# A change to a kernel

A Trainium2 kernel in raw Bass. Each change is traced through the code before it is run; then its result is given, and at the end why.

## The inputs

From the reference program:

~~~python
kernel_name = 'mk_decoder_postln_d1_seqx_r8_991e30'
~~~

The reference program's inputs, by name, type and shape:

~~~text
x: float32 [64, 128, 128]
ctx_768: float32 [64, 77, 96]
mask_BxS2_bf1: bool [64, 77]
L0_attn_W_qkv: float32 [128, 384]
L0_attn_b_qkv: float32 [384]
L0_attn_W_proj: float32 [128, 128]
L0_attn_b_proj: float32 [128]
L0_xattn_Wq: float32 [128, 128]
L0_xattn_Wk: float32 [96, 128]
L0_xattn_Wv: float32 [96, 128]
L0_xattn_Wo: float32 [128, 128]
L0_ffn_phi_w: float32 [2048, 128]
L0_ffn_phi_b: float32 [2048]
L0_ffn_expert_w: float32 [64, 128, 128]
L0_ffn_expert_b: float32 [64, 128]
~~~

## The kernel

This version passes the check below. Parts that the changes do not touch are left out, as marked.

~~~python
from contextlib import ExitStack
import numpy as np
import concourse.bass as bass
from concourse import mybir
ALU = mybir.AluOpType
ACT = mybir.ActivationFunctionType
X = mybir.AxisListType.X
F32 = mybir.dt.float32
F32R = mybir.dt.float32r
F16 = mybir.dt.float16
BF16 = mybir.dt.bfloat16
U8 = mybir.dt.uint8
B, S, D = 64, 128, 128
TOKENS = B * S
J, JP, CD = 77, 78, 96
HEADS, HD = 16, 8
SCALE = float(HD) ** -0.5
EXPERTS, SLOTS = 64, 32
NP = EXPERTS * SLOTS
MADE = SLOTS // 2
EPS = 1e-5
# ... lines 22 to 33 stand in the diff
    def __init__(self, i, c):
        self.known = isinstance(i, int)
        self.par = c % 2
        self.half = i + c // 2
        self.n = i * 2 + c
    def __sub__(self, s):
        return Item(self.half, self.par - s)
    def __add__(self, s):
        return Item(self.half, self.par + s)
    def within(self, n):
        return not self.known or 0 <= self.n < n
    def after(self, per, c):
        return self.n * per + c
    def turn(self, per, c):
        return self.half * per + c
def steps(eng, n, lag, step, ahead=0, unroll=4):
    lo = (lag + 3) // 2
    hi = lo + (n - ahead - 2 * lo) // unroll * (unroll // 2)
    for k in range(2 * lo):
        step(Item(k // 2, k % 2))
    with eng.Fori(0, (hi - lo) // (unroll // 2)) as i:
        for c in range(unroll):
            step(Item(i * (unroll // 2) + lo, c))
    for k in range(2 * hi, n + lag):
        step(Item(k // 2, k % 2))
def reach(eng, sem, value):
    if not isinstance(value, int) or value > 0:
        eng.wait_ge(sem, value)
class Store:
    def __init__(self, nc, ctx, stage):
        self.nc, self.ctx, self.stage = nc, ctx, stage
    def sb(self, name, shape, dt=F32):
        return self.ctx.enter_context(self.nc.sbuf_tensor(f"{self.stage}_{name}", shape, dt))
    def ps(self, name, shape, dt=F32):
        return self.ctx.enter_context(self.nc.psum_tensor(f"{self.stage}_{name}", shape, dt))
    def sem(self, name):
        return self.ctx.enter_context(self.nc.semaphore(f"{self.stage}_{name}"))
def setup(nc, io, w):
    with ExitStack() as ctx:
        st = Store(nc, ctx, "setup")
# ... lines 74 to 76 left out
        bproj = st.sb("bproj", [1, 128])
        brep = st.sb("brep", [128, 2, 128])
        ones = st.sb("ones", [128, 128])
# ... lines 80 to 87 stand in the diff
        cross_loads = [(w.xq, io["xq"]), (w.xk, io["xk"]), (w.xv, io["xv"]), (w.xo, io["xo"])]
        @block.sync
# ... lines 90 to 99 stand in the diff
                act.dma_start(dst[:], src).then_inc(cross_loaded, 16)
            act.wait_ge(rep, 1)
            act.activation(warm[:], ones[:, 0:1], ACT.Exp)
# ... lines 103 to 112 stand in the diff
                dve.tensor_scalar(brep[:, n, :], ones[:], bqkv[:, c:c + 1], None, ALU.mult).then_inc(rep, 1)
            dve.tensor_copy(w.ident16[:], w.ident)
            dve.tensor_scalar(w.neg_ident[:], w.ident, -1.0, None, ALU.mult)
            dve.wait_ge(cross_loaded, 16 * len(cross_loads))
            dve.tensor_scalar(w.xqs[:], w.xq[:], SCALE, None, ALU.mult)
            dve.wait_ge(folded, 1)
# ... lines 119 to 123 left out
            dve.tensor_copy(w.b2[:], pb[:, 128:256]).then_inc(evac, 1)
        @block.tensor
        def _(pe):
# ... lines 127 to 135 left out
def attention(nc, io, w):
    GB = 4
    GROUPS = B // GB
    x_in = io["x"].rearrange("(q b s) d -> q s b d", q=4, s=S)
    with ExitStack() as ctx:
        st = Store(nc, ctx, "attn")
# ... lines 142 to 148 left out
        mx = st.sb("mx", [128, GB])
        nb = [st.sb(f"nb{i}", [128, GB]) for i in range(2)]
        pr = [st.sb(f"pr{i}", [128, 512]) for i in range(2)]
        sums = [st.sb(f"sums{i}", [128, GB]) for i in range(2)]
        pT = [st.sb(f"pT{i}", [128, 512]) for i in range(2)]
        rinv = st.sb("rinv", [128, GB])
        y = [st.sb(f"y{i}", [128, GB, 128]) for i in range(2)]
        stats = st.sb("stats", [128, GB, 6])
        mv = [st.sb(f"mv{i}", [128, GB, 2]) for i in range(2)]
        veps = st.sb("veps", [128, GB])
        rstd = [st.sb(f"rstd{i}", [128, GB]) for i in range(2)]
        shift = [st.sb(f"shift{i}", [128, GB]) for i in range(2)]
        psU, psS, psT, psX = (st.ps(n, [128, 512]) for n in ("U", "S", "T", "X"))
        psO = [st.ps(f"O{i}", [128, 512]) for i in range(2)]
        psV = st.ps("V", [128, 2, 512])
        V = psV[:, :, 0:258].rearrange("p i (b e) -> p i b e", b=2)
        xT_loaded = [st.sem("xT_loaded0"), st.sem("xT_loaded1")]
        x_loaded = [st.sem(f"x_loaded{q}") for q in range(4)]
        (u_made, v_made, s_made, uT_ready, v_ready, rb_ready, a_ready, f_ready, p_ready, pT_made, pT_ready,
         o_made, mv_ready, rstd_ready, shift_ready, x1_ready, x1T_made, x1T_kept, low_ready, band_done, f2_done,
         mx_done, y_chain, pool_chain) = (
            st.sem(n) for n in ("u_made", "v_made", "s_made", "uT_ready", "v_ready", "rb_ready", "a_ready",
# ... lines 171 to 176 stand in the diff
        def groups(k, lag):
            return [k - lag] if 0 <= k - lag < GROUPS else []
        STEPS = range(GROUPS + 5)
        @block.gpsimd
        def _(pool):
# ... lines 182 to 184 left out
            for k in STEPS:
                for g in groups(k, 1):
                    pool.wait_ge(band_done, 3 * g + 1)
                    pool.tensor_tensor(band[4][:], band[1][:], band[2][:], ALU.add).then_inc(low_ready, 1)
                for g in groups(k, 3):
                    pool.wait_ge(mv_ready, g + 1)
                    pool.tensor_tensor(veps[:], mv[g % 2][:, :, 1], w.eps[:, 0:GB], ALU.add).then_inc(pool_chain, 1)
                    pool.wait_ge(pool_chain, g + 1)
                    reach(pool, x1_ready, g - 1)
                    pool.tensor_tensor(rstd[g % 2][:], veps[:], w.neg_half[:, 0:GB], ALU.pow).then_inc(rstd_ready, 1)
        @block.sync
        def _(sync):
# ... lines 197 to 202 stand in the diff
                for g in groups(k, 0):
                    pe.wait_ge(xT_loaded[g % 2], 16 * (g // 2 + 1))
                    reach(pe, uT_ready, g)
# ... lines 206 to 211 left out
                    ins.then_inc(v_made, 1)
# ... lines 213 to 242 left out
        def _(act):
            for k in STEPS:
# ... lines 245 to 269 left out
                for g in groups(k, 1):
# ... lines 271 to 273 left out
                    for b in range(GB):
                        c = slice(b * 128, (b + 1) * 128)
                        ins = act.activation(pr[g % 2][:, c], f2[g % 2][:, c], ACT.Exp, bias=nb[g % 2][:, b:b + 1],
                                             scale=0.5, accum_out=sums[g % 2][:, b:b + 1])
# ... lines 278 to 288 stand in the diff
                    reach(dve, f_ready, g)
                    av = a[g % 2][:]
                    dve.tensor_scalar(band[0][:], av, T_095, 2.0, ALU.is_gt, ALU.add)
                    dve.tensor_scalar(band[1][:], av, T_025, -1.4, ALU.is_lt, ALU.mult)
                    dve.tensor_scalar(band[2][:], av, T_01, -0.4, ALU.is_lt, ALU.mult).then_inc(band_done, 1)
                for g in groups(k, 0):
                    dve.wait_ge(v_made, g + 1)
                    reach(dve, a_ready, g)
                    dve.tensor_scalar(rb[:].rearrange("p (i b) -> p i b", i=2), V[:, :, :, 128], w.beta[:], SCALE,
                                      ALU.add, ALU.mult).then_inc(rb_ready, 1)
# ... lines 299 to 326 left out
                for g in groups(k, 1):
# ... lines 328 to 335 left out
                    dve.tensor_tensor(f2[g % 2][:], band[5][:], av, ALU.mult).then_inc(f2_done, 1)
# ... lines 337 to 339 left out
                for g in groups(k, 3):
                    dve.wait_ge(rstd_ready, g + 1)
                    reach(dve, x1_ready, g - 1)
                    dve.scalar_tensor_tensor(out=shift[g % 2][:], in0=mv[g % 2][:, :, 0], scalar=-1.0,
                                             in1=rstd[g % 2][:], op0=ALU.mult, op1=ALU.mult).then_inc(shift_ready, 1)
                for g in groups(k, 1):
                    dve.wait_ge(mx_done, g + 1)
                    dve.tensor_scalar(nb[g % 2][:], mx[:], -0.5, None, ALU.mult).then_inc(f_ready, 1)
# ... lines 348 to 368 stand in the diff
        stats = st.sb("stats", [128, 6])
        mv = [st.sb(f"mv{i}", [128, 2]) for i in range(2)]
# ... lines 371 to 654 stand in the diff
        diff = st.sb("diff", [128, 16, 128])
        psW = st.ps("W", [128, NP])
        diff_done, w_made, wh_done = (st.sem(n) for n in ("diff_done", "w_made", "wh_done"))
# ... lines 658 to 663 left out
        def _(dve):
# ... lines 665 to 676 left out
        def _(pe):
# ... lines 678 to 683 left out
        def _(act):
# ... lines 685 to 689 left out
def gather_slots(nc, io, w, psX):
    TILES = TOKENS // 128
    UNITS = 2 * TILES
    KEEPS = 3
    with ExitStack() as ctx:
        st = Store(nc, ctx, "gather")
        mx = [st.sb(f"mx{i}", [128, 2, 16], F32R) for i in range(2)]
# ... lines 697 to 711 left out
        stored = [st.sem(f"stored{i}") for i in range(KEEPS)]
# ... lines 713 to 719 left out
        def _(sync):
# ... lines 721 to 728 left out
        def _(pe):
# ... lines 730 to 758 left out
        def _(act):
# ... lines 760 to 784 left out
        def _(dve):
# ... lines 786 to 825 left out
        st = Store(nc, ctx, "expert")
        xt = st.sb("xt", [128, 4, 512])
        stats = st.sb("stats", [128, 16, 6])
        mv = st.sb("mv", [128, 16, 2])
        veps = st.sb("veps", [128, 16])
        rstd = st.sb("rstd", [128, 16])
# ... lines 832 to 836 left out
        psT = st.ps("T", [128, 16, 128])
# ... lines 838 to 848 left out
            def statistics(c):
                dve.wait_ge(t_made, c + 1)
                for k in PARTS[c]:
                    ins = dve.bn_stats(stats[:, k, :], psT[:, k, :])
                ins.then_inc(st_done, 1)
                dve.wait_ge(st_done, c + 1)
                dve.memset(w.scratch[:], 0.0)
                for k in PARTS[c]:
                    ins = dve.bn_aggr(mv[:, k, :], stats[:, k, :])
                ins.then_inc(mv_ready, 1)
            def normalise(c):
                dve.wait_ge(rstd_ready, c + 1)
                for k in PARTS[c]:
                    ins = dve.tensor_scalar(n[:, k, :], psT[:, k, :], mv[:, k, 0:1], rstd[:, k:k + 1],
                                            ALU.subtract, ALU.mult)
                ins.then_inc(n_ready, 1)
# ... lines 865 to 940 left out
def mix_slots(nc, w, out):
    TILES = TOKENS // 128
    UNITS = 2 * TILES
    READS = 3
    with ExitStack() as ctx:
        st = Store(nc, ctx, "mix")
        read = [st.sb(f"read{i}", [128, 2, 16, 32]) for i in range(READS)]
        high = [st.sb(f"high{i}", [128, 16]) for i in range(2)]
        less = [st.sb(f"less{i}", [128, 2, 16, 32]) for i in range(2)]
        mx = [st.sb(f"mx{i}", [128, 16], F32R) for i in range(2)]
        e = [st.sb(f"e{i}", [128, 16, EXPERTS]) for i in range(2)]
        sums = [st.sb(f"sums{i}", [128, 16]) for i in range(2)]
# ... lines 953 to 956 left out
        stats = st.sb("stats", [128, 6])
        mv = [st.sb(f"mv{i}", [128, 2]) for i in range(2)]
        veps = st.sb("veps", [128, 1])
        rstd = [st.sb(f"rstd{i}", [128, 1]) for i in range(2)]
        shift = [st.sb(f"shift{i}", [128, 1]) for i in range(2)]
        res = [st.sb(f"res{i}", [128, 2, 128]) for i in range(2)]
        psL = [st.ps(f"L{i}", [128, 2, 512]) for i in range(2)]
        psT = st.ps("T", [128, 8, 128])
# ... lines 965 to 969 left out
        y_done, st_done, mv_ready, ve_done, rstd_ready, shift_ready, res_ready = (
            st.sem(n) for n in ("y_done", "st_done", "mv_ready", "ve_done", "rstd_ready", "shift_ready", "res_ready"))
        loaded = [st.sem(f"loaded{i}") for i in range(READS)]
        stored = [st.sem("stored0"), st.sem("stored1")]
# ... lines 974 to 997 left out
        def _(pe):
            for k in ORDER:
                for t in tiles(k, 0):
                    at = slice(t * 128, t * 128 + 128)
# ... lines 1002 to 1030 left out
        def _(act):
# ... lines 1032 to 1052 left out
        def _(dve):
            def invert_sums(u):
                dve.wait_ge(e_ready, u + 1)
                dve.tensor_reduce(sums[u % 2][:], e[u % 2][:], X, ALU.add).then_inc(sum_done, 1)
                dve.wait_ge(sum_done, u + 1)
                reach(dve, c_ready, u - 1)
                dve.reciprocal(rinv[u % 2][:], sums[u % 2][:]).then_inc(rinv_ready, 1)
# ... lines 1060 to 1085 left out
        def _(pool):
            def divide(u):
                pool.wait_ge(rinv_ready, u + 1)
                reach(pool, cT_made, u - 1)
                pool.tensor_tensor(cc[u % 2][:], e[u % 2][:],
                                   rinv[u % 2][:].unsqueeze(2).to_broadcast([128, 16, EXPERTS]), ALU.mult)\
                    .then_inc(c_ready, 1)
            for k in ORDER:
# ... lines 1094 to 1102 left out
                for t in tiles(k, 7):
# ... lines 1104 to 1107 left out
                    pool.tensor_tensor(rstd[t % 2][:], veps[:], w.neg_half[:, 0:1], ALU.pow).then_inc(rstd_ready, 1)
                    pool.wait_ge(rstd_ready, t + 1)
# ... lines 1110 to 1113 left out
def decoder_block(nc, io, out):
    with ExitStack() as ctx:
        st = Store(nc, ctx, "kept")
        w = Weights()
        w.xres = st.sb("xres", [128, TOKENS])
# ... lines 1119 to 1133 stand in the diff
        with ExitStack() as first:
            sf = Store(nc, first, "first")
            w.x1T = sf.sb("x1T", [128, TOKENS])
            w.m, w.w2a, w.b2 = sf.sb("m", [128, 128]), sf.sb("w2a", [128, 129]), sf.sb("b2", [128, 128])
# ... lines 1138 to 1147 stand in the diff
        w.yk = w.phi
        w.kept = nc.dram_tensor("kept_logits", (TOKENS, 2, SLOTS - MADE, 32), F32, kind="Internal").ap()
# ... lines 1150 to 1162 left out
def kernel(**inputs):
    import concourse.bacc as bacc
    from concourse.bass_utils import run_bass_kernel_spmd
    get = lambda name: np.asarray(inputs[name])
# ... lines 1167 to 1177 stand in the diff
    }
    nc = bacc.Bacc("TRN2", target_bir_lowering=False, num_devices=1)
    arrays, io = {}, {}
    for name, a in host.items():
        a = np.ascontiguousarray(a)
        arrays[f"in_{name}"] = a
        io[name] = nc.dram_tensor(f"in_{name}", a.shape, mybir.dt.from_np(a.dtype), kind="ExternalInput").ap()
# ... lines 1185 to 1188 left out
~~~

## The check

Each version is built for the chip and then run in the instruction-level simulator with its race detector on. The run must end, and the outputs must be finite and agree with the reference within bounds. A version can fail by a data race, a semaphore race, a deadlock, NaN or inf, wrong values, a read of memory that it has not written, or a refusal by the build. The simulator fills memory that was never written with NaN and refuses most reads of bytes that still belong to an earlier tile. The race detector takes semaphore waits and drains, with what follows from them, as order. Queue order serves between TensorE's matmuls and transposes, except in the row-tile case below; on another engine it does not order a compute instruction's write after an earlier compute instruction's read, whatever the distance. It also counts as data races, when nothing orders them, two engines on one PSUM bank and 32-partition quadrant, reads included; two matmuls from different row tiles of one tiling mode into one bank and quadrant; and two Pool instructions in which different Q7 cores both read or both write the same 16 partitions, the cores being counted from each operand's start partition. A wait on an engine's compute instruction covers its earlier compute instructions. Most reads of SBUF or PSUM bytes last written under another tensor's name are refused, padding included.

## Change 1, to the kernel above

~~~diff
--- before.py
+++ after.py
@@ -22,12 +22,12 @@
 FILL = float(np.uint32(0x7F7F0000).view(np.float32))
 T_01, T_025, T_085, T_095 = (float(np.float32(np.log(p / (1 - p)))) for p in (0.1, 0.25, 0.85, 0.95))
 ROWS = range(0, 128, 32)
-C_IDENT, C_HEAD, C_SEL, C_END = 0, 128, 132, 136
+C_IDENT, C_ROW, C_SEL, C_END = 0, 128, 129, 133
 def constants():
     k = np.arange(128)
     c = np.zeros((128, C_END), np.float32)
-    c[:, C_IDENT:C_HEAD] = np.eye(128)
-    c[:, C_HEAD:C_SEL] = (k[:, None] % 32) // HD == np.arange(4)[None, :]
+    c[:, C_IDENT:C_ROW] = np.eye(128)
+    c[:, C_ROW] = k % 32 == 3
     c[:, C_SEL:C_END] = k[:, None] % 32 == np.arange(4)[None, :]
     return c
 class Item:
@@ -80,8 +80,8 @@
         warm = st.sb("warm", [128, 1])
         pa = st.ps("pa", [128, 512])
         pb = st.ps("pb", [128, 512])
-        loaded, cross_loaded, mask_clear, rep, folded, evac = (
-            st.sem(n) for n in ("loaded", "cross_loaded", "mask_clear", "rep", "folded", "evac"))
+        loaded, cross_loaded, rep, folded, evac = (
+            st.sem(n) for n in ("loaded", "cross_loaded", "rep", "folded", "evac"))
         block = ctx.enter_context(nc.Block())
         loads = [(wT, io["w_qkvT"].rearrange("(c e) d -> e c d", c=3)), (wproj, io["w_proj"]), (bqkv, io["b_qkv"]),
                  (bproj, io["b_proj"]), (w.consts, io["consts"])]
@@ -90,10 +90,7 @@
         def _(sync):
             for dst, src in loads:
                 sync.dma_start(dst[:], src).then_inc(loaded, 16)
-            sync.wait_ge(mask_clear, 1)
-            for p in ROWS:
-                sync.dma_start(w.mask[p:p + 1, :], io["mask"]).then_inc(w.mask_loaded, 16)
-            sync.dma_start(w.maskT[:], io["maskT"]).then_inc(w.mask_loaded, 16)
+            sync.dma_start(w.mask[:], io["mask"]).then_inc(w.mask_loaded, 16)
         @block.scalar
         def _(act):
             for dst, src in cross_loads:
@@ -103,10 +100,8 @@
         @block.vector
         def _(dve):
             dve.memset(ones[:], 1.0).then_inc(rep, 1)
-            dve.memset(w.mask[:].bitcast(mybir.dt.uint32), 0).then_inc(mask_clear, 1)
             dve.memset(w.neg_half[:], -0.5)
             dve.memset(w.eps[:], EPS)
-            dve.memset(w.ones16[:], 1.0)
             dve.wait_ge(loaded, 16 * len(loads))
             dve.wait_ge(rep, 1)
             for n, c in enumerate((0, 2)):
@@ -171,6 +166,7 @@
                                 "f_ready", "p_ready", "pT_made", "pT_ready", "o_made", "mv_ready",
                                 "rstd_ready", "shift_ready", "x1_ready", "x1T_made", "x1T_kept", "low_ready",
                                 "band_done", "f2_done", "mx_done", "y_chain", "pool_chain"))
+        fill_made = st.sem("fill_made")
         block = ctx.enter_context(nc.Block())
         def residual(g):
             return slice(g * 512, (g + 1) * 512)
@@ -197,6 +193,9 @@
             for g in range(GROUPS):
                 reach(sync, s_made, g - 1)
                 sync.dma_start(xTg[g % 2][:], io["xT"][:, residual(g)]).then_inc(xT_loaded[g % 2], 16)
+                if g == 1:
+                    sync.wait_ge(fill_made, 1)
+                    sync.dma_start(w.fill_by_batch, w.fills[:]).then_inc(w.fill_stored, 16)
         @block.tensor
         def _(pe):
             for k in STEPS:
@@ -278,11 +277,9 @@
                     ins.then_inc(p_ready, 1)
         @block.vector
         def _(dve):
-            dve.wait_ge(w.mask_loaded, 16 * (len(ROWS) + 1))
-            dve.tensor_scalar(w.fillT[:], w.maskT[:], 1.0, FILL, ALU.subtract, ALU.mult)
-            dve.memset(w.fill[:].rearrange("a (b t) -> a b t", t=JP)[:, :, J], -FILL)
-            dve.tensor_scalar(w.fill[:].rearrange("a (b t) -> a b t", t=JP)[:, :, 0:J],
-                              w.mask[:].rearrange("a (b t) -> a b t", t=J), 1.0, FILL, ALU.subtract, ALU.mult)
+            dve.wait_ge(w.mask_loaded, 16)
+            dve.memset(w.fills[:, J:JP], -FILL)
+            dve.tensor_scalar(w.fills[:, 0:J], w.mask[:], 1.0, FILL, ALU.subtract, ALU.mult).then_inc(fill_made, 1)
             for k in STEPS:
                 for g in groups(k, 1):
                     dve.wait_ge(a_ready, g + 1)
@@ -348,21 +345,18 @@
 def attend_context(nc, io, w):
     PAIRS = B // 2
     HW = 4 * JP
+    WIDE = 256 + 2 * JP
     with ExitStack() as ctx:
         st = Store(nc, ctx, "cross")
         cg = [st.sb(f"cg{i}", [CD, 2 * JP]) for i in range(2)]
-        qkh = [st.sb(f"qkh{i}", [128, 256 + 2 * JP], F32R) for i in range(2)]
-        qkl = [st.sb(f"qkl{i}", [128, 256 + 2 * JP], F32R) for i in range(2)]
-        fp = [st.sb(f"fp{i}", [128, 2, JP], BF16) for i in range(2)]
-        fb = [st.sb(f"fb{i}", [J, 2]) for i in range(2)]
-        kbh = [st.sb(f"kbh{i}", [128, 2, 4, JP], F32R) for i in range(2)]
-        kbl = [st.sb(f"kbl{i}", [128, 2, 4, JP], F32R) for i in range(2)]
-        vd = [st.sb(f"vd{i}", [128, 8, 160]) for i in range(2)]
+        qk = [st.sb(f"qk{i}", [128, 2, WIDE], F32R) for i in range(2)]
+        pack = [st.sb(f"pack{i}", [128, 4, WIDE], F32R) for i in range(2)]
+        vd = [st.sb(f"vd{i}", [128, 8, 160]) for i in range(3)]
         od = st.sb("od", [128, 160])
         mx = [st.sb(f"mx{i}", [128, 128], F32R) for i in range(2)]
         pick = st.sb("pick", [128, 4, JP], F32R)
         mT = st.sb("mT", [128, 128], F32R)
-        pT = st.sb("pT", [128, 4, 4, 128])
+        pT = [st.sb(f"pT{i}", [128, 4, 4, 128]) for i in range(2)]
         rs = st.sb("rs", [128, 128])
         oT = [st.sb(f"oT{i}", [128, 128]) for i in range(2)]
         y = [st.sb(f"y{i}", [128, 128]) for i in range(2)]
@@ -371,284 +365,278 @@
         veps = st.sb("veps", [128, 1])
         rstd = [st.sb(f"rstd{i}", [128, 1]) for i in range(2)]
         xp = [st.sb(f"xp{i}", [128, 128]) for i in range(2)]
+        halves = nc.dram_tensor("cross_halves", (2, 2, 128, WIDE), F32, kind="Internal").ap()
         psS = st.ps("S", [128, 2, 512])
         psP = st.ps("P", [J, 4, 4, 128])
         psO = st.ps("O", [128, 2, 128])
         psM = st.ps("M", [128, 512])
-        QUERY, KEY, BOTH = slice(0, 256), slice(256, 256 + 2 * JP), slice(0, 256 + 2 * JP)
+        QUERY, KEY = slice(0, 256), slice(256, WIDE)
         c_loaded = [st.sem("c_loaded0"), st.sem("c_loaded1")]
-        qk_made, qkh_ready, qkl_ready, kbh_ready, kbl_ready, v_made, vd_ready, fp_ready, fb_ready = (
-            st.sem(n) for n in ("qk_made", "qkh_ready", "qkl_ready", "kbh_ready", "kbl_ready", "v_made", "vd_ready",
-                                "fp_ready", "fb_ready"))
+        stored = [st.sem("stored0"), st.sem("stored1")]
+        packed = [st.sem("packed0"), st.sem("packed1")]
+        qk_made, high_ready, low_ready, v_made, vd_ready = (
+            st.sem(n) for n in ("qk_made", "high_ready", "low_ready", "v_made", "vd_ready"))
         s_made, mx_ready, m_made, mT_ready, t_made, e_ready, av_made, rs_ready, oT_ready = (
             st.sem(n) for n in ("s_made", "mx_ready", "m_made", "mT_ready", "t_made", "e_ready", "av_made", "rs_ready",
                                 "oT_ready"))
-        pj_made, y_done, st_done, mv_ready, ve_done, rstd_ready, x2_ready, xT_made, xh_ready, xl_ready = (
+        pj_made, y_done, st_done, mv_ready, ve_done, rstd_ready, x2_ready, x2_kept, xT_made, xh_ready, xl_ready = (
             st.sem(n) for n in ("pj_made", "y_done", "st_done", "mv_ready", "ve_done", "rstd_ready", "x2_ready",
-                                "xT_made", "xh_ready", "xl_ready"))
-        consts_set = st.sem("consts_set")
+                                "x2_kept", "xT_made", "xh_ready", "xl_ready"))
+        pack_set, consts_set, od_set = st.sem("pack_set"), st.sem("consts_set"), st.sem("od_set")
         block = ctx.enter_context(nc.Block())
-        def earlier(r, b, s):
-            return r + (b - s) // 2, (b - s) % 2
+        PACKS = 6 * 16
+        STEPS = range(-2, B + 3)
+        def is_batch(n):
+            return 0 <= n < B
         def blocks(t):
             return t.rearrange("j c (h e) -> j c h e", e=40)[:, :, :, 0:8]
+        def tokens(n):
+            return slice(n * 128, n * 128 + 128)
         @block.sync
         def _(sync):
             sync.dma_start(w.phi[:], io["phi"].rearrange("(c r) d -> r c d", r=128)).then_inc(w.phi_loaded, 16)
             sync.dma_start(w.bias[:], io["phi_b"]).then_inc(w.phi_loaded, 16)
-            def step(r):
-                if r.within(PAIRS):
-                    reach(sync, v_made, r.after(1, -1))
-                    sync.dma_start(cg[r.par][:], io["ctxT"][:, bass.ds(r.n * 2 * JP, 2 * JP)])\
-                        .then_inc(c_loaded[r.par], 16)
-            steps(sync, PAIRS, 0, step)
+            def load_context(r):
+                reach(sync, v_made, r - 1)
+                sync.dma_start(cg[r % 2][:], io["ctxT"][:, r * 2 * JP:(r + 1) * 2 * JP]).then_inc(c_loaded[r % 2], 16)
+            load_context(0)
+            sync.wait_ge(pack_set, 2)
+            sync.wait_ge(w.fill_stored, 16)
+            for r in range(PAIRS):
+                if r + 1 < PAIRS:
+                    load_context(r + 1)
+                reach(sync, t_made, 2 * r - 2)
+                own = pack[r % 2][:].bitcast(F32)
+                fill = w.fill[r:r + 1].unsqueeze(1).to_broadcast([4, 4, 2 * JP])
+                sync.dma_start(own[3:128:32, :, KEY], fill).then_inc(packed[r % 2], 16)
+                sync.wait_ge(low_ready, r + 1)
+                sync.dma_start(halves[r % 2].rearrange("h p c -> p h c"), qk[r % 2][:].bitcast(F32))\
+                    .then_inc(stored[r % 2], 16)
+                sync.wait_ge(stored[r % 2], 16 * (r // 2 + 1))
+                high, low = (halves[r % 2, i].rearrange("(e q) c -> e q c", q=4) for i in range(2))
+                for j, cols, src in ((0, slice(0, WIDE), high), (1, QUERY, low), (1, KEY, high), (2, QUERY, high),
+                                     (2, KEY, low)):
+                    sync.dma_start(own[j:128:4, :, cols], src[:, :, cols]).then_inc(packed[r % 2], 16)
         @block.tensor
         def _(pe):
-            pe.wait_ge(consts_set, 1)
-            def queries_keys(r, _):
-                pe.wait_ge(c_loaded[r.par], r.turn(16, 16))
-                pe.matmul(psM[:, QUERY], w.xqs[:], w.x1T[:, bass.ds(r.n * 256, 256)], start=True, stop=True)
-                pe.matmul(psM[:, KEY], w.xk[:], cg[r.par][:], start=True, stop=True).then_inc(qk_made, 1)
-            def own_values(r, _):
+            held = []
+            def take_bank(reader, count):
+                for sem, value in held:
+                    pe.wait_ge(sem, value)
+                held[:] = [(reader, count)]
+            def queries_keys(r):
+                take_bank(low_ready, r + 1)
+                pe.wait_ge(c_loaded[r % 2], 16 * (r // 2 + 1))
+                pe.matmul(psM[:, QUERY], w.xqs[:], w.x1T[:, r * 256:(r + 1) * 256], start=True, stop=True)
+                pe.matmul(psM[:, KEY], w.xk[:], cg[r % 2][:], start=True, stop=True).then_inc(qk_made, 1)
+            def own_values(r):
+                take_bank(vd_ready, r + 1)
                 for b in range(2):
-                    ins = pe.matmul(psM[0:J, b * 128:(b + 1) * 128], cg[r.par][:, b * JP:b * JP + J], w.xv[:],
+                    ins = pe.matmul(psM[0:J, b * 128:(b + 1) * 128], cg[r % 2][:, b * JP:b * JP + J], w.xv[:],
                                     start=True, stop=True)
                 ins.then_inc(v_made, 1)
-            def turn_max(r, b):
-                pe.wait_ge(mx_ready, r.after(4, 2 * b + 2))
-                pe.matmul(psM[:, 0:128], mx[b][:], w.neg_ident[:], start=True, stop=True).then_inc(m_made, 1)
-            def project(r, b):
-                pe.wait_ge(oT_ready, r.after(2, b + 1))
-                pe.matmul(psM[:, 0:128], oT[b][:], w.xo[:], start=True, stop=True).then_inc(pj_made, 1)
-            def turn_x2(r, b):
-                pe.wait_ge(x2_ready, r.after(2, b + 1))
-                pe.transpose(psM[:, 0:128], xp[b][:], w.ident).then_inc(xT_made, 1)
-            USES = [(project, y_done, 2, 0), (queries_keys, qkl_ready, 0, None), (turn_max, mT_ready, 1, 0),
-                    (turn_x2, xl_ready, 2, 0), (project, y_done, 2, 1), (own_values, vd_ready, 0, None),
-                    (turn_max, mT_ready, 1, 1), (turn_x2, xl_ready, 2, 1)]
-            def use_bank(k, n):
-                make, _, lag, b = USES[n]
-                if not (k - lag).within(PAIRS):
-                    return
-                for back in range(1, 17):
-                    m = n - back
-                    _, read, lag_m, b_m = USES[m % 8]
-                    r = k - lag_m + m // 8
-                    if r.within(PAIRS):
-                        pe.wait_ge(read, r.after(1, 1) if b_m is None else r.after(2, b_m + 1))
-                        break
-                make(k - lag, b)
-            def scores(r, b, half):
-                if b == 0 and half == 0:
-                    pe.wait_ge(fp_ready, r.after(1, 1))
-                    pe.wait_ge(kbh_ready, r.after(1, 1))
-                    pe.wait_ge(kbl_ready, r.after(1, 1))
-                reach(pe, mx_ready, r.after(4, 2 * b + half))
-                bc = slice(b * 128, b * 128 + 128)
-                for i in range(2):
-                    g = 32 * (2 * half + i)
-                    gr = slice(g, g + 32)
-                    out = psS[:, i, 0:HW]
-                    kh_, kl_ = kbh[r.par][gr, b, :, :], kbl[r.par][gr, b, :, :]
-                    pe.matmul(out, qkh[r.par][gr, bc], kh_, start=True, stop=False)
-                    pe.matmul(out, qkl[r.par][gr, bc], kh_, start=False, stop=False)
-                    pe.matmul(out, qkh[r.par][gr, bc], kl_, start=False, stop=False)
-                    fill = fp[r.par][g:g + 1, b, :].unsqueeze(1).to_broadcast([1, 4, JP])
-                    ins = pe.matmul(out, w.ones16[g:g + 1, :], fill, start=False, stop=True)
+            def turn_max(n):
+                pe.wait_ge(mx_ready, 2 * n + 2)
+                take_bank(mT_ready, n + 1)
+                pe.matmul(psM[:, 0:128], mx[n % 2][:], w.neg_ident[:], start=True, stop=True).then_inc(m_made, 1)
+            def project(n):
+                pe.wait_ge(oT_ready, n + 1)
+                take_bank(y_done, n + 1)
+                pe.matmul(psM[:, 0:128], oT[n % 2][:], w.xo[:], start=True, stop=True).then_inc(pj_made, 1)
+            def turn_x2(n):
+                pe.wait_ge(x2_ready, n + 1)
+                take_bank(xl_ready, n + 1)
+                pe.transpose(psM[:, 0:128], xp[n % 2][:], w.ident).then_inc(xT_made, 1)
+            def scores(n, half):
+                r, b = n // 2, n % 2
+                if n % 2 == 0 and half == 0:
+                    pe.wait_ge(packed[r % 2], PACKS * (r // 2 + 1))
+                reach(pe, mx_ready, 2 * n + half)
+                for q in range(4):
+                    for i in range(2):
+                        g = 32 * (2 * half + i)
+                        row = pack[r % 2][g:g + 32, q, :]
+                        ins = pe.matmul(psS[:, i, q * JP:(q + 1) * JP], row[:, b * 128:b * 128 + 128],
+                                        row[:, 256 + b * JP:256 + (b + 1) * JP], start=True, stop=True,
+                                        skip_group_check=True)
                 ins.then_inc(s_made, 1)
-            def turned_scores(r, b):
-                reach(pe, e_ready, r.after(4, 2 * b))
-                bc = slice(b * 128, b * 128 + 128)
-                for h in range(4):
-                    for n, (ks, qs) in enumerate(((kbh, qkh), (kbl, qkh), (kbh, qkl))):
-                        for g in range(4):
-                            gr = slice(32 * g, 32 * g + 32)
-                            pe.matmul(psP[:, g, h, :], ks[r.par][gr, b, h, 0:J], qs[r.par][gr, bc],
-                                      start=(h == 0 and n == 0), stop=False, skip_group_check=True)
-                pe.wait_ge(mT_ready, r.after(2, b + 1))
-                for h in range(4):
-                    for g in range(4):
-                        gr = slice(32 * g, 32 * g + 32)
-                        ins = pe.matmul(psP[:, g, h, :], pick[gr, h, 0:J], mT[gr, :], start=False, stop=True,
+            def turned_scores(n):
+                r, b = n // 2, n % 2
+                reach(pe, e_ready, n)
+                for q in range(4):
+                    for i in range(4):
+                        row = pack[r % 2][32 * i:32 * i + 32, q, :]
+                        pe.matmul(psP[:, i, q, :], row[:, 256 + b * JP:256 + b * JP + J], row[:, b * 128:b * 128 + 128],
+                                  start=(q == 0), stop=False, skip_group_check=True)
+            def shift(n):
+                pe.wait_ge(mT_ready, n + 1)
+                for q in range(4):
+                    for i in range(4):
+                        gr = slice(32 * i, 32 * i + 32)
+                        ins = pe.matmul(psP[:, i, q, :], pick[gr, q, 0:J], mT[gr, :], start=False, stop=True,
                                         skip_group_check=True)
                 ins.then_inc(t_made, 1)
-            def values(r, b):
-                if b == 0:
-                    pe.wait_ge(vd_ready, r.after(1, 1))
-                pe.wait_ge(e_ready, r.after(4, 2 * b + 2))
-                reach(pe, oT_ready, r.after(2, b))
-                for h in range(4):
-                    for g in range(4):
-                        pe.matmul(psO[32 * g:32 * g + 32, 0, :], vd[r.par][:, 4 * b + g, 32 * h:32 * h + 32],
-                                  pT[:, g, h, :], start=(h == 0), stop=(h == 3), skip_group_check=True)
-            def sums(r, b):
-                for h in range(4):
-                    for g in range(4):
-                        ins = pe.matmul(psO[32 * g:32 * g + 32, 1, :], od[:, 32 * h:32 * h + 32], pT[:, g, h, :],
-                                        start=(h == 0), stop=(h == 3), skip_group_check=True)
+            def values(n, part):
+                if part == 0:
+                    pe.wait_ge(vd_ready, n // 2 + 1)
+                    pe.wait_ge(e_ready, n + 1)
+                    reach(pe, oT_ready, n)
+                for i in range(2 * part, 2 * part + 2):
+                    for q in range(4):
+                        pe.matmul(psO[32 * q:32 * q + 32, 0, :], vd[n // 2 % 3][:, 4 * (n % 2) + q, 32 * i:32 * i + 32],
+                                  pT[n % 2][:, i, q, :], start=(i == 0), stop=(i == 3), skip_group_check=True)
+            def sums(n):
+                for i in range(4):
+                    for q in range(4):
+                        ins = pe.matmul(psO[32 * q:32 * q + 32, 1, :], od[:, 32 * i:32 * i + 32], pT[n % 2][:, i, q, :],
+                                        start=(i == 0), stop=(i == 3), skip_group_check=True)
                 ins.then_inc(av_made, 1)
-            def step(k):
-                r = k - 1
-                for b in range(2):
-                    r1, b1 = earlier(r, b, 1)
-                    if r.within(PAIRS):
-                        scores(r, b, 0)
-                    use_bank(k, 4 * b)
-                    if r.within(PAIRS):
-                        scores(r, b, 1)
-                    use_bank(k, 4 * b + 1)
-                    if r1.within(PAIRS):
-                        values(r1, b1)
-                    use_bank(k, 4 * b + 2)
-                    if r1.within(PAIRS):
-                        sums(r1, b1)
-                    use_bank(k, 4 * b + 3)
-                    if r.within(PAIRS):
-                        turned_scores(r, b)
-            for k in range(PAIRS + 2):
-                step(Item(k // 2, k % 2))
+            for n in STEPS:
+                if n == 0:
+                    pe.wait_ge(consts_set, 1)
+                if n == 2:
+                    pe.wait_ge(od_set, 2)
+                if is_batch(n):
+                    scores(n, 0)
+                if is_batch(n - 3):
+                    project(n - 3)
+                if is_batch(n - 2):
+                    values(n - 2, 0)
+                if is_batch(n):
+                    scores(n, 1)
+                if is_batch(n - 2):
+                    values(n - 2, 1)
+                if is_batch(n + 2):
+                    if n % 2 == 0:
+                        queries_keys(n // 2 + 1)
+                    else:
+                        own_values(n // 2 + 1)
+                if is_batch(n - 2):
+                    sums(n - 2)
+                if is_batch(n):
+                    turn_max(n)
+                    turned_scores(n)
+                if is_batch(n - 3):
+                    turn_x2(n - 3)
+                if is_batch(n):
+                    shift(n)
         @block.scalar
         def _(act):
-            act.wait_ge(consts_set, 1)
-            def exponentials(r, b):
-                act.wait_ge(t_made, r.after(2, b + 1))
-                if b == 0:
-                    act.wait_ge(fb_ready, r.after(1, 1))
-                reach(act, av_made, r.after(2, b))
+            def exponentials(n):
+                act.wait_ge(t_made, n + 1)
+                reach(act, av_made, n - 1)
                 for half in range(2):
                     hs = slice(2 * half, 2 * half + 2)
-                    act.activation(pT[0:J, hs, :, :], psP[:, hs, :, :], ACT.Exp, bias=fb[r.par][:, b:b + 1])\
-                        .then_inc(e_ready, 1)
-            def keep_max(r, b):
-                act.wait_ge(m_made, r.after(2, b + 1))
-                reach(act, t_made, r.after(2, b))
-                act.copy(mT[:], psM[:, 0:128]).then_inc(mT_ready, 1)
-            def keep_high(r, b):
-                act.wait_ge(xT_made, r.after(2, b + 1))
-                act.copy(w.xh[:, bass.ds(r.n * 256 + b * 128, 128)], psM[:, 0:128]).then_inc(xh_ready, 1)
-            def step(k):
-                r = k - 1
-                for b in range(2):
-                    r1, b1 = earlier(r, b, 1)
-                    if r1.within(PAIRS):
-                        exponentials(r1, b1)
-                    if b == 0 and k.within(PAIRS):
-                        act.wait_ge(qk_made, k.after(1, 1))
-                        reach(act, t_made, (k - 1).after(2, 0))
-                        act.copy(qkh[k.par][:], psM[:, BOTH]).then_inc(qkh_ready, 1)
-                    if b == 1 and k.within(PAIRS):
-                        act.wait_ge(v_made, k.after(1, 1))
-                        reach(act, av_made, (k - 1).after(2, 0))
-                        act.copy(blocks(vd[k.par][0:J]), psM[0:J, 0:256].rearrange("j (c h e) -> j c h e", c=8, h=4))\
+                    ins = act.activation(pT[n % 2][0:J, hs, :, :], psP[:, hs, :, :], ACT.Exp)
+                ins.then_inc(e_ready, 1)
+            for n in STEPS:
+                if n == 1:
+                    act.wait_ge(od_set, 1)
+                if is_batch(n - 1):
+                    exponentials(n - 1)
+                if is_batch(n + 2):
+                    r = n // 2 + 1
+                    if n % 2 == 0:
+                        act.wait_ge(qk_made, r + 1)
+                        reach(act, stored[r % 2], 16 * (r // 2))
+                        act.copy(qk[r % 2][:, 0, :], psM[:, 0:WIDE]).then_inc(high_ready, 1)
+                    else:
+                        act.wait_ge(v_made, r + 1)
+                        act.wait_ge(consts_set, 1)
+                        reach(act, av_made, 2 * r - 4)
+                        act.copy(blocks(vd[r % 3][0:J]), psM[0:J, 0:256].rearrange("j (c h e) -> j c h e", c=8, h=4))\
                             .then_inc(vd_ready, 1)
-                    if r.within(PAIRS):
-                        keep_max(r, b)
-                    if (k - 2).within(PAIRS):
-                        keep_high(k - 2, b)
-            steps(act, PAIRS, 2, step)
+                if is_batch(n):
+                    act.wait_ge(m_made, n + 1)
+                    reach(act, t_made, n)
+                    act.copy(mT[:], psM[:, 0:128]).then_inc(mT_ready, 1)
+                if is_batch(n - 3):
+                    act.wait_ge(xT_made, n - 2)
+                    act.copy(w.xh[:, tokens(n - 3)], psM[:, 0:128]).then_inc(xh_ready, 1)
         @block.vector
         def _(dve):
             for i in range(2):
+                dve.tensor_copy(pack[i][:, :, QUERY], w.fill_row.unsqueeze(2).to_broadcast([128, 4, 256]))
+                dve.memset(pack[i][:, :, KEY].bitcast(F32), 0.0).then_inc(pack_set, 1)
+            for i in range(2):
                 dve.memset(xp[i][:, 127:128], 1.0)
                 dve.memset(mx[i][:].bitcast(F32), 0.0)
+            for i in range(3):
                 dve.memset(vd[i][:], 0.0)
-            dve.memset(pT[64:128], 0.0)
-            dve.memset(od[:], 0.0).then_inc(consts_set, 1)
-            dve.wait_ge(consts_set, 1)
-            dve.memset(blocks(od[0:J].unsqueeze(1)), 1.0)
             dve.tensor_copy(pick[:], w.sel.unsqueeze(2).to_broadcast([128, 4, JP])).then_inc(consts_set, 1)
-            def peak(r, b, half):
-                dve.wait_ge(s_made, r.after(4, 2 * b + half + 1))
+            def split_low(r):
+                dve.wait_ge(high_ready, r + 1)
+                dve.tensor_tensor(qk[r % 2][:, 1, :], psM[:, 0:WIDE], qk[r % 2][:, 0, :], ALU.subtract)\
+                    .then_inc(low_ready, 1)
+            def peak(n, half):
+                dve.wait_ge(s_made, 2 * n + half + 1)
                 if half == 0:
-                    reach(dve, m_made, (r - 1).after(2, b + 1))
-                dve.tensor_reduce(mx[b][:].rearrange("t (g i) -> t g i", i=32)[:, 2 * half:2 * half + 2, 0:4],
+                    reach(dve, m_made, n - 1)
+                dve.tensor_reduce(mx[n % 2][:].rearrange("t (g i) -> t g i", i=32)[:, 2 * half:2 * half + 2, 0:4],
                                   psS[:, :, 0:HW].rearrange("p i (h t) -> p i h t", h=4), X, ALU.max)\
                     .then_inc(mx_ready, 1)
-            def invert_sums(r, b):
-                dve.wait_ge(av_made, r.after(2, b + 1))
-                reach(dve, oT_ready, r.after(2, b))
+            def add_residual(n):
+                dve.wait_ge(pj_made, n + 1)
+                reach(dve, x2_kept, n - 1)
+                dve.tensor_tensor(y[n % 2][:], psM[:, 0:128], w.xres[:, tokens(n)], ALU.add).then_inc(y_done, 1)
+                dve.wait_ge(y_done, n + 1)
+                dve.bn_stats(stats[:], y[n % 2][:]).then_inc(st_done, 1)
+            def aggregate(n):
+                dve.wait_ge(st_done, n + 1)
+                dve.memset(w.scratch[:], 0.0)
+                dve.bn_aggr(mv[n % 2][:], stats[:]).then_inc(mv_ready, 1)
+            def normalise(n):
+                dve.wait_ge(rstd_ready, n + 1)
+                reach(dve, xT_made, n - 1)
+                dve.tensor_scalar(xp[n % 2][:, 0:127], y[n % 2][:, 0:127], mv[n % 2][:, 0:1], rstd[n % 2][:],
+                                  ALU.subtract, ALU.mult).then_inc(x2_ready, 1)
+            def invert_sums(n):
+                dve.wait_ge(av_made, n + 1)
+                reach(dve, oT_ready, n)
                 dve.reciprocal(rs[:], psO[:, 1, :]).then_inc(rs_ready, 1)
-            def divide(r, b):
-                dve.wait_ge(rs_ready, r.after(2, b + 1))
-                reach(dve, pj_made, (r - 1).after(2, b + 1))
-                dve.tensor_tensor(oT[b][:], psO[:, 0, :], rs[:], ALU.mult).then_inc(oT_ready, 1)
-            def add_residual(r, b):
-                dve.wait_ge(pj_made, r.after(2, b + 1))
-                dve.tensor_tensor(y[b][:], psM[:, 0:128], w.xres[:, bass.ds(r.n * 256 + b * 128, 128)], ALU.add)\
-                    .then_inc(y_done, 1)
-            def statistics(r, b):
-                dve.wait_ge(y_done, r.after(2, b + 1))
-                dve.bn_stats(stats[:], y[b][:]).then_inc(st_done, 1)
-            def aggregate(r, b):
-                dve.wait_ge(st_done, r.after(2, b + 1))
-                dve.memset(w.scratch[:], 0.0)
-                dve.bn_aggr(mv[b][:], stats[:]).then_inc(mv_ready, 1)
-            def normalise(r, b):
-                dve.wait_ge(rstd_ready, r.after(2, b + 1))
-                reach(dve, xT_made, (r - 1).after(2, b + 1))
-                dve.tensor_scalar(xp[b][:, 0:127], y[b][:, 0:127], mv[b][:, 0:1], rstd[b][:],
-                                  ALU.subtract, ALU.mult).then_inc(x2_ready, 1)
-            def keep_residual(r, b):
-                dve.tensor_scalar(w.xres[:, bass.ds(r.n * 256 + b * 128, 128)], y[b][:], mv[b][:, 0:1], rstd[b][:],
-                                  ALU.subtract, ALU.mult)
-            def low_part(r, b):
-                at = bass.ds(r.n * 256 + b * 128, 128)
-                dve.wait_ge(xh_ready, r.after(2, b + 1))
-                dve.tensor_tensor(w.xl[:, at], psM[:, 0:128], w.xh[:, at], ALU.subtract).then_inc(xl_ready, 1)
-            def step(k):
-                r = k - 1
-                for b in range(2):
-                    r1, b1 = earlier(r, b, 1)
-                    if r.within(PAIRS):
-                        peak(r, b, 0)
-                    if (k - 2).within(PAIRS):
-                        add_residual(k - 2, b)
-                        statistics(k - 2, b)
-                    if r.within(PAIRS):
-                        peak(r, b, 1)
-                    if (k - 2).within(PAIRS):
-                        aggregate(k - 2, b)
-                    if b == 0 and k.within(PAIRS):
-                        dve.wait_ge(qkh_ready, k.after(1, 1))
-                        dve.tensor_tensor(qkl[k.par][:], psM[:, BOTH], qkh[k.par][:], ALU.subtract).then_inc(qkl_ready, 1)
-                    if (k - 2).within(PAIRS):
-                        normalise(k - 2, b)
-                        keep_residual(k - 2, b)
-                    if r1.within(PAIRS):
-                        invert_sums(r1, b1)
-                        divide(r1, b1)
-                    if (k - 2).within(PAIRS):
-                        low_part(k - 2, b)
-            steps(dve, PAIRS, 2, step)
+            def low_part(n):
+                dve.wait_ge(xh_ready, n + 1)
+                dve.tensor_tensor(w.xl[:, tokens(n)], psM[:, 0:128], w.xh[:, tokens(n)], ALU.subtract)\
+                    .then_inc(xl_ready, 1)
+            def divide(n):
+                dve.wait_ge(rs_ready, n + 1)
+                reach(dve, pj_made, n - 1)
+                dve.tensor_tensor(oT[n % 2][:], psO[:, 0, :], rs[:], ALU.mult).then_inc(oT_ready, 1)
+            for n in STEPS:
+                if is_batch(n):
+                    peak(n, 0)
+                if is_batch(n - 3):
+                    add_residual(n - 3)
+                if is_batch(n):
+                    peak(n, 1)
+                if is_batch(n - 3):
+                    aggregate(n - 3)
+                if is_batch(n + 2) and n % 2 == 0:
+                    split_low(n // 2 + 1)
+                if is_batch(n - 3):
+                    normalise(n - 3)
+                if is_batch(n - 2):
+                    invert_sums(n - 2)
+                if is_batch(n - 3):
+                    low_part(n - 3)
+                if is_batch(n - 2):
+                    divide(n - 2)
         @block.gpsimd
         def _(pool):
-            def keep_own(dst, src, r):
-                keys = src[r.par][:, KEY].rearrange("p (b t) -> p b t", b=2).unsqueeze(2).to_broadcast([128, 2, 4, JP])
-                own = w.head.unsqueeze(1).unsqueeze(3).to_broadcast([128, 2, 4, JP])
-                return pool.tensor_tensor(dst[r.par][:], keys, own, ALU.mult)
-            def inverse_deviation(r, b):
-                pool.wait_ge(mv_ready, r.after(2, b + 1))
-                pool.tensor_tensor(veps[:], mv[b][:, 1:2], w.eps[:, 0:1], ALU.add).then_inc(ve_done, 1)
-                pool.wait_ge(ve_done, r.after(2, b + 1))
-                pool.tensor_tensor(rstd[b][:], veps[:], w.neg_half[:, 0:1], ALU.pow).then_inc(rstd_ready, 1)
-            def step(k):
-                for b in range(2):
-                    if b == 0 and k.within(PAIRS):
-                        reach(pool, s_made, (k - 1).after(4, 0))
-                        pool.tensor_copy(fp[k.par][:], w.fill[:, bass.ds(k.n * 2 * JP, 2 * JP)]
-                                         .rearrange("p (b t) -> p b t", b=2)).then_inc(fp_ready, 1)
-                    if b == 1 and k.within(PAIRS):
-                        reach(pool, e_ready, (k - 1).after(4, 0))
-                        pool.tensor_copy(fb[k.par][:], w.fillT[:, bass.ds(k.n * 2, 2)]).then_inc(fb_ready, 1)
-                    if (k - 2).within(PAIRS):
-                        inverse_deviation(k - 2, b)
-                    if b == 0 and k.within(PAIRS):
-                        pool.wait_ge(qkh_ready, k.after(1, 1))
-                        reach(pool, t_made, (k - 1).after(2, 0))
-                        keep_own(kbh, qkh, k).then_inc(kbh_ready, 1)
-                        pool.wait_ge(qkl_ready, k.after(1, 1))
-                        keep_own(kbl, qkl, k).then_inc(kbl_ready, 1)
-            steps(pool, PAIRS, 2, step)
+            for i in range(2):
+                pool.memset(pT[i][64:128], 0.0)
+            pool.memset(od[:], 0.0).then_inc(od_set, 1)
+            pool.wait_ge(od_set, 1)
+            pool.memset(blocks(od[0:J].unsqueeze(1)), 1.0).then_inc(od_set, 1)
+            for n in range(B):
+                pool.wait_ge(mv_ready, n + 1)
+                pool.tensor_tensor(veps[:], mv[n % 2][:, 1:2], w.eps[:, 0:1], ALU.add).then_inc(ve_done, 1)
+                pool.wait_ge(ve_done, n + 1)
+                reach(pool, x2_kept, n - 1)
+                pool.tensor_tensor(rstd[n % 2][:], veps[:], w.neg_half[:, 0:1], ALU.pow).then_inc(rstd_ready, 1)
+                pool.wait_ge(rstd_ready, n + 1)
+                pool.tensor_scalar(w.xres[:, tokens(n)], y[n % 2][:], mv[n % 2][:, 0:1], rstd[n % 2][:],
+                                   ALU.subtract, ALU.mult).then_inc(x2_kept, 1)
 def prepare_slots(nc, w):
     with ExitStack() as ctx:
         st = Store(nc, ctx, "prep")
@@ -1119,15 +1107,15 @@
         w.xh = st.sb("xh", [128, TOKENS], F32R)
         w.xl = st.sb("xl", [128, TOKENS], F32R)
         w.consts = st.sb("consts", [128, C_END])
-        w.ident = w.consts[:, C_IDENT:C_HEAD]
-        w.head = w.consts[:, C_HEAD:C_SEL]
+        w.ident = w.consts[:, C_IDENT:C_ROW]
+        w.fill_row = w.consts[:, C_ROW:C_SEL]
         w.sel = w.consts[:, C_SEL:C_END]
         w.ident16 = st.sb("ident16", [128, 128], F16)
         w.neg_ident = st.sb("neg_ident", [128, 128], F32R)
         w.neg_half = st.sb("neg_half", [128, 16])
         w.eps = st.sb("eps", [128, 16])
         w.scratch = st.sb("scratch", [128, 1])
-        w.mask_loaded = st.sem("mask_loaded")
+        w.mask_loaded, w.fill_stored = st.sem("mask_loaded"), st.sem("fill_stored")
         w.phi_loaded, w.we_loaded, w.be_loaded = (st.sem(n) for n in ("phi_loaded", "we_loaded", "be_loaded"))
         w.phi = st.sb("phi", [128, 16, 128])
         w.bias = st.sb("bias", [128, 16])
@@ -1138,10 +1126,9 @@
             w.cvec, w.beta = sf.sb("cvec", [128, 1]), sf.sb("beta", [128, 1])
             w.xq, w.xqs, w.xo = sf.sb("xq", [128, 128]), sf.sb("xqs", [128, 128]), sf.sb("xo", [128, 128])
             w.xk, w.xv = sf.sb("xk", [CD, 128]), sf.sb("xv", [CD, 128])
-            w.mask = sf.sb("mask", [128, B * J], U8)
-            w.fill = sf.sb("fill", [128, B * JP], BF16)
-            w.maskT, w.fillT = sf.sb("maskT", [J, B], U8), sf.sb("fillT", [J, B])
-            w.ones16 = sf.sb("ones16", [128, 128], BF16)
+            w.mask, w.fills = sf.sb("mask", [B, J], U8), sf.sb("fills", [B, JP])
+            fill = nc.dram_tensor("kept_fill", (B, JP), F32, kind="Internal").ap()
+            w.fill_by_batch, w.fill = fill, fill.rearrange("(r b) t -> r (b t)", b=2)
             setup(nc, io, w)
             attention(nc, io, w)
             attend_context(nc, io, w)
@@ -1167,11 +1154,12 @@
     x = get("x").reshape(TOKENS, D)
     context = np.zeros((B, JP, CD), np.float32)
     context[:, :J] = get("ctx_768")
+    by_dim = np.arange(D).reshape(4, 32).T.reshape(D)
     host = {
-        "x": x, "xT": x.T, "ctxT": context.reshape(B * JP, CD).T, "mask": get("mask_BxS2_bf1").reshape(1, B * J), "maskT": get("mask_BxS2_bf1").T,
+        "x": x, "xT": x.T, "ctxT": context.reshape(B * JP, CD).T, "mask": get("mask_BxS2_bf1"),
         "w_qkvT": get("L0_attn_W_qkv").T, "b_qkv": get("L0_attn_b_qkv").reshape(3, D).T,
         "w_proj": get("L0_attn_W_proj"), "b_proj": get("L0_attn_b_proj").reshape(1, D),
-        "xq": get("L0_xattn_Wq"), "xk": get("L0_xattn_Wk"), "xv": get("L0_xattn_Wv"), "xo": get("L0_xattn_Wo"),
+        "xq": get("L0_xattn_Wq")[:, by_dim], "xk": get("L0_xattn_Wk")[:, by_dim], "xv": get("L0_xattn_Wv"), "xo": get("L0_xattn_Wo"),
         "phi": get("L0_ffn_phi_w"), "phi_b": get("L0_ffn_phi_b").reshape(16, 128).T,
         "expert_w": get("L0_ffn_expert_w"), "expert_bT": get("L0_ffn_expert_b").T,
         "consts": constants(),
~~~

### Trace

1. Hunks in order.
- Constants: `C_HEAD` becomes `C_ROW`, one column `k % 32 == 3`; `C_END` is 133.
- Setup: `mask_clear`, its wait and the memsets of `w.mask` and `w.ones16` go; one DMA raises `w.mask_loaded` by 16.
- Attention: new `fill_made`; VectorE writes `w.fills` [64, 78]; SP stores it on `w.fill_stored`.
- `attend_context` is unrolled: `qk`, `pack` (F32R, WIDE = 412), three `vd`, two `pT`, DRAM `halves`; semaphores `stored`, `packed`, `high_ready`, `low_ready`, `x2_kept`, `pack_set`, `od_set`; banks psS, psP, psO, psM.
- `decoder_block`: `w.fill_row`, DRAM `kept_fill`. Host: `xq`, `xk` columns permuted by `by_dim`.

2. Mask and fill. `dve.wait_ge(w.mask_loaded, 16)` matches the single DMA. The memset covers column 77 and the `tensor_scalar` columns 0:77, so all 78 are written; `fill_made` sits on the later one and covers both. SP waits for `fill_made` 1 at g = 1, which depends on nothing SP issues later. The first read of `w.fill` follows `sync.wait_ge(w.fill_stored, 16)`.

3. Writers of `pack`. VectorE initialises all of QUERY and KEY, `pack_set` reaching 2 before any DMA. The DMAs write rows `j:128:4` for j = 0, 1, 2, and `3:128:32` in KEY: disjoint. The partition step is in dim 0. Six DMAs give 96 = `PACKS`. Can increments of two trips mix on `packed[r % 2]`? Trip r = 2 waits `t_made` 2, raised by `shift(1)`, which TensorE issues after its wait `packed[0] >= 96` in `scores(0, 0)`. The same wait covers the reads of `pack[0]` by batches 0 and 1. For r = 31 it is `t_made` 60, batch 59, pair 29: right.

4. `halves` and `qk`. The store waits `low_ready` r+1; `split_low` waited `high_ready`, so both halves are covered. The five loads follow `stored >= 16*(r//2+1)`. Is `halves[0]` rewritten at r = 2 under the reads of r = 0? `t_made` 2 follows `packed[0] >= 96`, closing it. ScalarE rewrites `qk[r % 2]` after `stored >= 16*(r//2)`; VectorE's half follows through `high_ready`. The increment of `stored[0]` to 32 follows `low_ready` 3, hence ScalarE's wait at 16.

5. Layout. Partition p = 4e+q of `qk` holds original dimension 32q+e. Destination row 4e+j, slot q takes it. Row group i holds e = 8i..8i+7, so slot q, group i is head 4q+i. Rows j = 0, 1, 2 give high·high, low·high, high·low. Row 32i+3 gives 1·fill; other j = 3 rows give 0·0. `mx` column 32i+q transposes to `mT` row 32i+q, and `pick` selects row q of group i. `vd` slot 4b+c holds head 4c+h at column 40h; window 32i:32i+32 contains only block i at offset 8i, so output partition 32q+8i is dimension order. `od` matches. The fill formerly in `bias=fb` now arrives through row 3 in `turned_scores`. Column 77 holds -FILL, the same floor as before; fill minus max stays finite unless max is large and positive against 3.39e38, which it is not.

6. Context loads. `load_context(r)` waits `v_made` r-1, pair r-2's `own_values`, the last reader of `cg[r % 2]`. Floor division: n = -2 gives `queries_keys(0)`, n = -1 gives `own_values(0)`; n = 60, 61 give pair 31. Deadlock? SP at r = 1 calls `load_context(2)`, needing `v_made` 1 (n = -1). At r = 2, `load_context(3)` needs `own_values(1)` at n = 1, which needs only `packed[0]`. TensorE at n = 2 needs `packed[1]` and `c_loaded[0]` 32, both issued in trip 1. No cycle.

7. Bank psM. Order per step: `project(n-3)`, queries or values, `turn_max(n)`, `turn_x2(n-3)`, each waiting on the previous reader. ScalarE and VectorE reads are chained by `high_ready` and `xh_ready`. Step n = 4: `y_done` 2 comes from `add_residual(1)`, after `peak(4,0)`, whose `s_made` 9 precedes `project`. `turn_max(4)` needs `low_ready` 4 from `split_low(3)`, behind `aggregate(1)`. `turn_x2(1)` needs `mT_ready` 5 and `normalise(1)`, fed by Pool. `project(2)` in step 5 needs `divide(2)` and `low_part(1)` of step 4, fed by `turn_x2(1)`. ScalarE's order is exponentials, copy, `mT`, `xh`, agreeing with this.

8. psS, psP, psO. `scores` waits `mx_ready` 2n+half, the previous peak. Row groups write banks by i; half 1 reuses the banks from other row groups, ordered by that wait. Each matmul stands alone, so cleared bits do no harm. `turned_scores(n)` waits `e_ready` n, now one increment per batch; q = 0 clears each bank, later q overwrite, `shift` adds. `values(n, 0)` waits `oT_ready` n, covering both reads of psO; its group ends before `sums` starts in that bank, one start per quadrant. These full-height matmuls use no second row tile.

9. `pT`, `vd`, constants. `exponentials(n)` waits `av_made` n-1, batch n-2's sums. Pool zeroes rows 64:128; ScalarE waits `od_set` 1 before writing rows 0:77, TensorE `od_set` 2. Can `od_set` 1 be met ambiguously? The second increment follows Pool's own wait on the first. Pool cores: `pT[0][64:128]` and `pT[1][64:128]` start at the same partition, so the same cores serve them. The `od` memset starts at 0, so cores 4 to 7 write partitions 64:128, where cores 0 to 3 write them in the `pT` memsets, counted from start partition 64.

10. That last point against the check's rule: two Pool instructions in which different Q7 cores both write the same 16 partitions, cores counted from each operand's start partition, are a race. `pool.memset(pT[1][64:128], 0.0)` writes partitions 64:80 with core 0; `pool.memset(od[:], 0.0)` writes partitions 64:80 with core 4. No wait or increment stands between them. The Trainium skill, GPSIMD Engine Reference, states that consecutive Pool instructions are no barrier between cores. The rule as worded names partitions, not bytes; ordinary overlapping writes would race anyway, so this clause reaches different tensors. The old code ran these memsets on VectorE. This pair is met on every schedule at the block's start.

11. Remaining places. `vd[r % 3]` waits `av_made` 2r-4, pair r-3's last batch, and `consts_set` 1. `y[n % 2]` waits `x2_kept` n-1. `mv[n % 2]` follows the same wait in VectorE's stream. `rstd` waits `x2_kept` n-1; VectorE's `normalise(n-2)` precedes `aggregate(n)`, covered by `mv_ready` n+1. `veps` is ordered by `rstd_ready`. `stats`: `bn_stats(n)` follows the wait `y_done` n+1, which covers `bn_aggr(n-1)`. Pool's `xres` write follows `mv_ready`, after the read. `rs` waits `oT_ready` n. The `xp` column 127 memset is covered by `consts_set`. Dropping `w.fill` and `w.mask` frees about 15 KB; the SBUF total cannot be formed from the printed lines.

12. Weighing. Counts, layout and bank turns close. The one unclosed pair is the Pool memsets of step 10, certain on every schedule if the rule applies across tensors, as its wording suggests. If it needs shared bytes, the version passes, the riskiest access being the `pack` rewrite closed by `reach(sync, t_made, 2 * r - 2)`. A build refusal of strided-partition DMAs is possible but not shown. The forecast is a data race.

Verdict before the run: it fails with a data race (chance of passing: 35 in 100).

### Result

The version failed with a data race.

~~~text
RaceCondition: Serialization hazard (Pool instruction with Q7 core 0 writing SBUF partitions 64-79 then Pool instruction with Q7 core 4 writing SBUF partitions 64-79): the earlier instruction is Pool instruction #59 and engine Pool is only synchronized with Pool instructions through #57 when the current instruction issues; two Q7 cores both reading, or both writing, the same 16 SBUF partitions at the same time can corrupt data and hang the Pool engine (seen on trn2 hardware). Make the Pool engine wait for the earlier instruction's completion before it issues the current one.
Earlier instruction:
I-11165 :  PL Memset out=[dt.float32@cross_pT1_set+131072:[[2048, 64], [1, 2048]]] mode=Const constant=0 
Current instruction:
I-11166 :  PL Memset out=[dt.float32@cross_od_set:[[160, 128], [1, 160]]] mode=Const constant=0  update:S[cross_od_set]++1
~~~

## Trying a fix

Step 10 already found it: instruction #59, `pool.memset(pT[1][64:128], 0.0)`, uses core 0 on partitions 64-79, while the `od` memset uses core 4 there, with Pool synchronized only through #57. Starting the `pT` memsets at partition 0 gives both the same cores; no semaphore is needed.

~~~diff
--- before.py
+++ after.py
@@ -625,5 +625,5 @@
         def _(pool):
             for i in range(2):
-                pool.memset(pT[i][64:128], 0.0)
+                pool.memset(pT[i][:], 0.0)
             pool.memset(od[:], 0.0).then_inc(od_set, 1)
             pool.wait_ge(od_set, 1)
~~~

Every printed Pool operand in this block now starts at partition 0, so each core keeps its own 16 partitions. The wider memset also writes rows 0:64, which ScalarE later fills; its wait for `od_set` 1 comes before the first exponentials and covers both memsets. No count or allocation changes. The remaining risk is a later fault in the rewritten block that this early stop hid, such as a bank turn or wrong values. Chance of passing: 86 in 100.

The patched version passed the check.

The run confirms that starting the `pT` memsets at partition 0 ends the race, and that no second fault lay behind it for this check; the patched version was not run on a chip. It is a cure: every partition now stays with one core across these memsets. Rows 0:64 of `pT` are zeroed needlessly, but no wait, count or part of the change is given up. The printed code shows no other place to mend.

## Why change 1 failed

The rule comes from the check and the message: different cores must not both write the same 16 partitions unordered, even in different tensors. The kernel before the change ran both memsets on VectorE, outside this rule. With equal start partitions the same core serves the same partitions, so the rule does not apply. The message reports corruption and hangs seen on trn2.

The trace in hindsight. Steps 9 and 10 decided it.

Step 6 is false in "needs only `packed[0]`": `own_values(1)` also follows `queries_keys(1)`, which waits `c_loaded[1]` 16. That load is issued in trip 0, so no cycle arises.

Step 12's doubts are settled for the check: the rule reaches across tensors, and the build accepted the strided-partition DMAs. Step 11 left the SBUF total unformed; the build accepted it. Step 12's "one unclosed pair" falls short: by the code, the memset of `pT[0]` is just as unordered before `od`; the message names only the one at i = 1, and the patched line is the same for both.

To carry over. When work moves onto Pool, compare the operands' start partitions in Pool instructions that no wait orders. Where different cores would both read or both write the same 16 partitions, even in different tensors, put a completion wait between the two instructions, or give the operands equal start partitions where the wider access is harmless.
